# A change to a kernel

A Trainium2 kernel in Tile. Each change is traced through the code before it is run; then its result is given, and at the end why.

## The inputs

From the reference program:

~~~python
kernel_name = 'mk_adj_preln_d4_adj_256_105b7a'
~~~

The reference program's inputs, by name, type and shape:

~~~text
x: float32 [16, 1024, 256]
adj: int32 [1024, 1024]
L0_gnn_W: float32 [256, 256]
L0_gnn_a: float32 [512, 1]
L1_gnn_W: float32 [256, 256]
L1_gnn_a: float32 [512, 1]
L2_gnn_w_qkv: float32 [256, 768]
L2_gnn_ln1_g: float32 [256]
L2_gnn_ln1_b: float32 [256]
L2_gnn_ln2_g: float32 [256]
L2_gnn_ln2_b: float32 [256]
L2_gnn_w1: float32 [256, 256]
L2_gnn_b1: float32 [256]
L2_gnn_w2: float32 [256, 256]
L2_gnn_b2: float32 [256]
L3_gnn_W: float32 [4, 256, 64]
L3_gnn_a: float32 [4, 128]
~~~

## The kernel

This version passes the check below. Parts that the changes do not touch are left out, as marked.

~~~python
import heapq
import itertools
from collections import defaultdict
from contextlib import ExitStack
import concourse.bass as bass
import concourse.tile as tile
from concourse import mybir
from concourse.masks import make_identity
from concourse._compat import with_exitstack
F32 = mybir.dt.float32
BF16 = mybir.dt.bfloat16
U8 = mybir.dt.uint8
I32 = mybir.dt.int32
AF = mybir.ActivationFunctionType
ALU = mybir.AluOpType
AX = mybir.AxisListType
PSUM = bass.MemoryType.PSUM
P = 128
MASKED = -(2.0**100)
START = 3.0e38
EPS = 1e-5
H2 = 8
GAT_HIGH, GAT_LOW = 2.0**45, 2.0**-45
INV_HIGH, INV_LOW = 2.0**80, 2.0**-90
def rows(w):
    return w.rearrange("(k p) f -> p k f", p=P)
def flat(a):
    return a.rearrange("f o -> (f o)")
def one_row(v):
    return v.rearrange("(o f) -> o f", o=1)
def general_path(tc, x, adj, l0_w, l0_a, l1_w, l1_a, w_qkv, ln1_g, ln1_b, ln2_g, ln2_b, w1, b1, w2, b2, l3_w, l3_a, out):
    nc = tc.nc
    B, N, C = x.shape
    NT, KC, HALF = N // P, C // P, 512
    NH, TH = N // HALF, HALF // P
    D2 = C // H2
    SCALE2 = 1.0 / float(D2) ** 0.5
    H3, _, HS3 = l3_w.shape
    with ExitStack() as ctx:
        const = ctx.enter_context(tc.tile_pool(name="g_const", bufs=1))
        state = ctx.enter_context(tc.tile_pool(name="g_state", bufs=1))
        work = ctx.enter_context(tc.tile_pool(name="g_work", bufs=2))
        small = ctx.enter_context(tc.tile_pool(name="g_small", bufs=2))
        ps_sc = ctx.enter_context(tc.tile_pool(name="g_ps_sc", bufs=2, space=PSUM))
        ps_tp = ctx.enter_context(tc.tile_pool(name="g_ps_tp", bufs=2, space=PSUM))
        ps_mm = ctx.enter_context(tc.tile_pool(name="g_ps_mm", bufs=2, space=PSUM))
        ident = const.tile([P, P], F32, name="g_ident")
        make_identity(nc, ident)
        minus_half = const.tile([P, NT], F32, name="g_minus_half")
        nc.vector.memset(minus_half, -0.5)
        def spread(v, name):
            t = const.tile([P, v.shape[0]], F32, name=name)
            nc.scalar.dma_start(out=t, in_=one_row(v).to_broadcast([P, v.shape[0]]))
            return t
        def gat_weights(w_heads, a1s, a2s, name):
            heads = len(w_heads)
            hs = C // heads
            wx = const.tile([P, KC, C + heads], F32, name=f"{name}_wx")
            wd = const.tile([P, KC, heads], F32, name=f"{name}_wd")
            for h in range(heads):
                nc.scalar.dma_start(out=wx[:, :, h * hs : (h + 1) * hs], in_=rows(w_heads[h]))
            for h in range(heads):
                for a, to in ((a1s[h], wx[:, :, C + h]), (a2s[h], wd[:, :, h])):
                    ab = work.tile([P, hs], F32, tag="ab", name="g_ab")
                    nc.scalar.dma_start(out=ab, in_=one_row(a).to_broadcast([P, hs]))
                    for k in range(KC):
                        scr = work.tile([P, hs], F32, tag="ab", name="g_scr")
                        nc.vector.scalar_tensor_tensor(
                            scr, wx[:, k, h * hs : (h + 1) * hs], 1.0, ab, ALU.mult, ALU.mult,
                            accum_out=to[:, k : k + 1],
                        )
            return wx, wd
# ... lines 73 to 78 left out
        mask_nz = const.tile([P, NT, N], BF16, name="g_mask_nz")
        mask_pos = const.tile([P, NT, N], BF16, name="g_mask_pos")
        for t in range(NT):
            at = work.tile([P, N], I32, tag="u", name="g_at")
# ... lines 83 to 85 left out
        qkv_sb = const.tile([P, KC, 3 * C], F32, name="g_qkv")
        nc.scalar.dma_start(out=qkv_sb, in_=rows(w_qkv))
        w1_sb = const.tile([P, KC, C], F32, name="g_w1")
        nc.scalar.dma_start(out=w1_sb, in_=rows(w1))
        w2_sb = const.tile([P, KC, C], F32, name="g_w2")
        nc.scalar.dma_start(out=w2_sb, in_=rows(w2))
        b1_sb = const.tile([P, KC, 1], F32, name="g_b1")
        nc.scalar.dma_start(out=b1_sb, in_=b1.rearrange("(k p o) -> p k o", p=P, o=1))
        g1_sb, be1_sb = spread(ln1_g, "g_g1"), spread(ln1_b, "g_be1")
        g2_sb, be2_sb = spread(ln2_g, "g_g2"), spread(ln2_b, "g_be2")
        b2_sb = spread(b2, "g_b2")
        def norm_stats(src):
            stats = small.tile([P, NT, 2], F32, tag="stats", name="g_stats")
            for t in range(NT):
                st = small.tile([P, 6], F32, tag="bn", name="g_st")
                nc.vector.bn_stats(st, src[:, t, :])
                nc.vector.bn_aggr(stats[:, t, :], st)
            r = small.tile([P, NT], F32, tag="rstd", name="g_rstd")
            nc.gpsimd.tensor_scalar(r, stats[:, :, 1], EPS, None, ALU.add)
            nc.gpsimd.tensor_tensor(r, r, minus_half, ALU.pow)
            return stats, r
        def transpose_rows(src, dst, t, func):
            tp = ps_tp.tile([P, KC, P], F32, tag="tp", name="g_tp")
            for k in range(KC):
                nc.tensor.transpose(tp[:, k, :], src[:, k * P : (k + 1) * P], ident)
            nc.scalar.activation(dst[:, :, t * P : (t + 1) * P], tp, func)
        def project(dst, lhsT, rhs):
            for k in range(KC):
                nc.tensor.matmul(dst, lhsT=lhsT[:, k, :], rhs=rhs[:, k, :], start=(k == 0), stop=(k == KC - 1))
        def layer_of(xb, layer):
# ... lines 116 to 123 left out
            hT = state.tile([P, KC, N], F32, tag="hT", name="g_hT")
            y = state.tile([P, NT, C], F32, tag="y", name="g_y")
            for t in range(NT):
                xn = work.tile([P, C], F32, tag="xn", name="g_xn")
# ... lines 128 to 131 left out
            if layer == 2:
                qT = state.tile([P, KC, N], F32, tag="qT", name="g_qT")
                kT = state.tile([P, KC, N], F32, tag="kT", name="g_kT")
                for m in range(2 * KC):
                    for n in range(NH):
                        cols = slice(n * HALF, (n + 1) * HALF)
                        pm = ps_mm.tile([P, HALF], F32, tag="mm", name="g_pm")
                        project(pm, qkv_sb[:, :, m * P : (m + 1) * P], hT[:, :, cols])
                        nc.scalar.copy((qT, kT)[m // KC][:, m % KC, cols], pm)
            v = state.tile([P, NT, C + H3], F32, tag="v", name="g_v")
            for t in range(NT):
                pm = ps_mm.tile([P, HALF], F32, tag="mm", name="g_pm")
                project(pm[:, :width], hT[:, :, t * P : (t + 1) * P], wx)
                nc.scalar.copy(v[:, t, :width], pm[:, :width])
            for h in range(heads):
                if layer != 2:
                    dps = ps_sc.tile([P, N], F32, tag="sc", name="g_dps")
# ... lines 149 to 155 left out
                    dst = work.tile([P, N], F32, tag="dst", name="g_dst")
                    nc.scalar.copy(dst, dps)
                for t in range(NT):
                    u = work.tile([P, N], F32, tag="u", name="g_u")
                    top = small.tile([P, 1], F32, tag="top", name="g_top")
                    neg = small.tile([P, 2], F32, tag="neg", name="g_neg")
                    total = small.tile([P, 1], F32, tag="total", name="g_total")
                    if layer == 2:
                        r0, k = (h * D2) % P, (h * D2) // P
                        sc = ps_sc.tile([P, N], F32, tag="sc", name="g_sc")
# ... lines 166 to 175 left out
                    else:
# ... lines 177 to 180 left out
                        t1 = work.tile([P, N], F32, tag="t1", name="g_t1")
# ... lines 182 to 186 left out
                    pT = work.tile([P, NT, P], F32, tag="pT", name="g_pT")
                    for n in range(NH):
                        tp = ps_tp.tile([P, TH, P], F32, tag="tp", name="g_tpp")
# ... lines 190 to 193 left out
                    av = ps_mm.tile([P, HALF], F32, tag="mm", name="g_av")
                    for j in range(NT):
                        nc.tensor.matmul(av[:, :hs], lhsT=pT[:, j, :], rhs=v[:, j, cols], start=(j == 0), stop=(j == NT - 1))
                    inv = small.tile([P, 1], F32, tag="inv", name="g_inv")
# ... lines 198 to 201 left out
                    else:
                        nc.vector.tensor_scalar(yt, av[:, :hs], inv, None, ALU.mult)
            if layer == 0:
                for t in range(NT):
                    nc.vector.scalar_tensor_tensor(xb[:, t, :], y[:, t, :], 0.0, xb[:, t, :], ALU.max, ALU.add)
            elif layer == 2:
                feed_forward(xb, y)
            else:
                for t in range(NT):
                    e = work.tile([P, C], F32, tag="xn", name="g_e")
                    nc.vector.tensor_scalar(e, y[:, t, :], 0.0, None, ALU.min)
                    nc.scalar.activation(e, e, AF.Exp)
                    nc.vector.scalar_tensor_tensor(e, y[:, t, :], 0.0, e, ALU.max, ALU.add)
                    nc.vector.scalar_tensor_tensor(xb[:, t, :], e, -1.0, xb[:, t, :], ALU.add, ALU.add)
        def feed_forward(xb, y):
            stats, r = norm_stats(y)
            xT = state.tile([P, KC, N], F32, tag="qT", name="g_xT")
            uT = state.tile([P, KC, N], F32, tag="kT", name="g_uT")
            for t in range(NT):
                yt = y[:, t, :]
                nc.vector.scalar_tensor_tensor(yt, yt, stats[:, t, 0:1], g1_sb, ALU.subtract, ALU.mult)
                nc.vector.scalar_tensor_tensor(yt, yt, r[:, t : t + 1], be1_sb, ALU.mult, ALU.add)
                transpose_rows(yt, xT, t, AF.Copy)
                nc.gpsimd.tensor_add(yt, yt, b2_sb)
            for m in range(KC):
                for n in range(NH):
                    cols = slice(n * HALF, (n + 1) * HALF)
                    pm = ps_mm.tile([P, HALF], F32, tag="mm", name="g_pm")
                    project(pm, w1_sb[:, :, m * P : (m + 1) * P], xT[:, :, cols])
                    nc.scalar.activation(uT[:, m, cols], pm, AF.Relu, bias=b1_sb[:, m, :])
            for t in range(NT):
                pm = ps_mm.tile([P, HALF], F32, tag="mm", name="g_pm")
                project(pm[:, :C], uT[:, :, t * P : (t + 1) * P], w2_sb)
                nc.vector.tensor_add(y[:, t, :], y[:, t, :], pm[:, :C])
            stats, r = norm_stats(y)
            for t in range(NT):
                yt, xt = y[:, t, :], xb[:, t, :]
                nc.vector.scalar_tensor_tensor(yt, yt, stats[:, t, 0:1], g2_sb, ALU.subtract, ALU.mult)
                nc.vector.scalar_tensor_tensor(yt, yt, r[:, t : t + 1], be2_sb, ALU.mult, ALU.add)
                nc.gpsimd.tensor_add(xt, xt, yt)
        with tc.For_i(0, B, 1) as b:
            xb = state.tile([P, NT, C], F32, tag="x", name="g_x")
            nc.sync.dma_start(out=xb, in_=x[bass.ds(b, 1)].rearrange("o (t p) c -> p (o t) c", p=P))
            for layer in range(4):
                layer_of(xb, layer)
            nc.sync.dma_start(out=out[bass.ds(b, 1)].rearrange("o (t p) c -> p (o t) c", p=P), in_=xb)
def fast_path(tc, bad, x, adj, l0_w, l0_a, l1_w, l1_a, w_qkv, ln1_g, ln1_b, ln2_g, ln2_b, w1, b1, w2, b2, l3_w, l3_a, out):
    nc = tc.nc
    B, N, C = x.shape
    assert B % 2 == 0 and B > 2
    NT, KC, HALF = N // P, C // P, 512
    NH, TH = N // HALF, HALF // P
    D2 = C // H2
    SCALE2 = 1.0 / float(D2) ** 0.5
    H3, _, HS3 = l3_w.shape
    ALPHA = {0: 0.01, 1: 0.2, 3: 0.2}
    HEADS = {0: 1, 1: 1, 2: H2, 3: H3}
    QUAD = P // D2
    ctx = ExitStack()
    with ctx:
        const = ctx.enter_context(tc.tile_pool(name="const", bufs=1))
        state = ctx.enter_context(tc.tile_pool(name="state", bufs=2))
        work = ctx.enter_context(tc.tile_pool(name="work", bufs=2))
        small = ctx.enter_context(tc.tile_pool(name="small", bufs=2))
        ps_sc = ctx.enter_context(tc.tile_pool(name="ps_sc", bufs=2, space=PSUM))
        ps_acc = ctx.enter_context(tc.tile_pool(name="ps_acc", bufs=2, space=PSUM))
        ps_mm = ctx.enter_context(tc.tile_pool(name="ps_mm", bufs=2, space=PSUM))
        ctx.enter_context(tc.manual_schedule())
        xs = {}
        def load_x(b):
            xs[b] = state.tile([P, NT, C], F32, tag="x", name=f"x{b}", bufs=3)
            nc.sync.dma_start(out=xs[b], in_=x[b].rearrange("(t p) c -> p t c", p=P))
        load_x(0)
        ident = const.tile([P, P], F32, name="ident")
        make_identity(nc, ident)
        ident_b = work.tile([P, P], BF16, tag="o", name="ident_b", bufs=2)
        nc.vector.tensor_copy(ident_b, ident)
        minus_half = const.tile([P, 1], F32, name="minus_half")
        nc.vector.memset(minus_half, -0.5)
        def spread(v, name):
            t = const.tile([P, v.shape[0]], F32, name=name)
            nc.scalar.dma_start(out=t, in_=one_row(v).to_broadcast([P, v.shape[0]]))
            return t
        def gat_weights(w_heads, a1s, a2s, alpha, name):
            heads = len(w_heads)
            hs = C // heads
            wx = const.tile([P, KC, C + 3 * heads], F32, name=f"{name}_wx")
            for h in range(heads):
                nc.scalar.dma_start(out=wx[:, :, h * hs : (h + 1) * hs], in_=rows(w_heads[h]))
            for h in range(heads):
                for a, uses in ((a1s[h], ((0, alpha - 1.0),)), (a2s[h], ((1, 1.0 - alpha), (2, alpha)))):
                    ab = work.tile([P, hs], F32, tag="xn", name="ab", bufs=3)
                    nc.scalar.dma_start(out=ab, in_=one_row(a).to_broadcast([P, hs]))
                    for part, factor in uses:
                        for k in range(KC):
                            col = C + part * heads + h
                            scr = work.tile([P, hs], F32, tag="xn", name="scr", bufs=3)
                            nc.vector.scalar_tensor_tensor(
                                scr, wx[:, k, h * hs : (h + 1) * hs], factor, ab, ALU.mult, ALU.mult,
                                accum_out=wx[:, k, col : col + 1],
                            )
            return wx
        wx0 = gat_weights([l0_w], [flat(l0_a[:C])], [flat(l0_a[C:])], ALPHA[0], "l0")
        mask_nz = const.tile([P, NT, N], U8, name="mask_nz")
        mask_pos = const.tile([P, NT, N], U8, name="mask_pos")
        degree = const.tile([P, 2, NT], F32, name="degree")
        for t in range(NT):
            edges = work.tile([P, N], I32, tag="p", name="edges", bufs=9)
            nc.sync.dma_start(out=edges, in_=adj[t * P : (t + 1) * P, :])
            for which, (op, mask) in enumerate(((ALU.not_equal, mask_nz), (ALU.is_gt, mask_pos))):
                m = work.tile([P, N], BF16, tag="p", name="m", bufs=9)
                nc.vector.tensor_scalar(m, edges, 0.0, 0.0, op, ALU.add, accum_out=degree[:, which, t : t + 1])
                tp = ps_mm.tile([P, NT, P], BF16, tag="mm", name="tp_mask")
                for j in range(NT):
                    nc.tensor.transpose(tp[:, j, :], m[:, j * P : (j + 1) * P], ident_b)
                nc.scalar.copy(mask[:, :, t * P : (t + 1) * P], tp)
        load_x(1)
        load_x(2)
        wx1 = gat_weights([l1_w], [flat(l1_a[:C])], [flat(l1_a[C:])], ALPHA[1], "l1")
        qkv_sb = const.tile([P, KC, 3 * C], F32, name="qkv_sb")
        nc.scalar.dma_start(out=qkv_sb, in_=rows(w_qkv))
        w1_sb = const.tile([P, KC, C], F32, name="w1_sb")
        nc.scalar.dma_start(out=w1_sb, in_=rows(w1))
        w2_sb = const.tile([P, KC, C], F32, name="w2_sb")
        nc.scalar.dma_start(out=w2_sb, in_=rows(w2))
        b1_sb = const.tile([P, KC, 1], F32, name="b1_sb")
        nc.scalar.dma_start(out=b1_sb, in_=b1.rearrange("(k p o) -> p k o", p=P, o=1))
        g1_sb, be1_sb = spread(ln1_g, "g1_sb"), spread(ln1_b, "be1_sb")
        g2_sb, be2_sb = spread(ln2_g, "g2_sb"), spread(ln2_b, "be2_sb")
        b2_sb = spread(b2, "b2_sb")
        wx3 = gat_weights(
            [l3_w[h] for h in range(H3)], [l3_a[h, :HS3] for h in range(H3)],
            [l3_a[h, HS3:] for h in range(H3)], ALPHA[3], "l3",
        )
        WX = {0: wx0, 1: wx1, 2: qkv_sb[:, :, 2 * C :], 3: wx3}
        gat_seen = const.tile([P, 2, 3 * B], F32, name="gat_seen")
        inv_seen = const.tile([P, 2, B], F32, name="inv_seen")
        stages_t = [const.tile([P, HALF], F32, name=f"turned{i}") for i in range(2)]
# ... lines 340 to 344 left out
        number = itertools.count()
        def later(delay, fn, pe=0.0, dve=0.0):
            heapq.heappush(queue, (clock[0] + delay, next(number), fn, pe, dve))
        def step():
            due_at, _, fn, pe, dve = heapq.heappop(queue)
            clock[0] = max(clock[0], due_at) + pe
            fn()
            return pe, dve
        def side_work(most_pe, most_dve):
            pe = dve = 0.0
            while queue and queue[0][0] <= clock[0] and pe < most_pe and dve < most_dve:
                more_pe, more_dve = step()
                pe, dve = pe + more_pe, dve + more_dve
        def chain(*steps):
            def link(i):
                delay, fn, pe, dve, free = steps[i]
                def run():
                    if free is not None and not free():
                        later(0.5, run, 0.0, 0.0)
                        return
                    fn()
                    if i + 1 < len(steps):
                        link(i + 1)
                later(delay * haste[0], run, pe, dve)
            link(0)
        haste = [1.0]
        class Ring:
            def __init__(self, bufs, make):
                self.bufs, self.make, self.open = bufs, make, []
            def free(self):
                return len(self.open) < self.bufs or not self.open[-self.bufs][0]
            def take(self):
                assert self.free()
                self.open.append([True])
                return self.make(), self.open[-1]
        rings = {
            "xn": Ring(3, lambda: work.tile([P, C], F32, tag="xn", name="xn", bufs=3)),
            "hT": Ring(4, lambda: state.tile([P, KC, HALF], F32, tag="hT", name="hT", bufs=4)),
        }
        class Stage:
            def __init__(self, layer, b):
                self.layer, self.b, self.ready, self.next = layer, b, False, None
                self.done = 0
                self.heads = HEADS[layer]
                self.hs = C // self.heads
                self.began = False
            def begin(self):
                if self.began:
                    return
                self.began = True
                L = self.layer
# ... lines 396 to 401 left out
                self.v = state.tile([P, NT, self.heads, self.hs + 1], F32, tag=f"v{place}", name="v", bufs=1)
                if L == 2:
                    self.qT = state.tile([P, KC, N], F32, tag="big", name="qT", bufs=4)
                    self.kT = state.tile([P, KC, N], F32, tag="big", name="kT", bufs=4)
                    self.inv = small.tile([P, NH * 2 * 2, TH, 2], F32, tag="inv2", name="inv2")
                    nc.gpsimd.memset(self.v[:, :, :, self.hs], 1.0)
                else:
                    self.e = small.tile([P, NT, 3 * self.heads], F32, tag="e", name="e", bufs=4)
                if L in (2, 3):
                    self.y = state.tile([P, NT, C], F32, tag="y", name="y")
        def stats_of(src):
            st = small.tile([P, 6], F32, tag="bn", name="st", bufs=3)
            nc.vector.bn_stats(st, src)
            stats = small.tile([P, 2], F32, tag="stats", name="stats", bufs=10)
            nc.vector.bn_aggr(stats, st)
            r = small.tile([P, 1], F32, tag="rstd", name="rstd", bufs=10)
            nc.gpsimd.tensor_scalar(r, stats[:, 1:2], EPS, None, ALU.add)
            nc.gpsimd.tensor_tensor(r, r, minus_half, ALU.pow)
            return stats[:, 0:1], r
        def affine(y, m, r, g, b):
            nc.scalar.activation(y, y, AF.Identity, scale=-1.0, bias=m)
            nc.vector.scalar_tensor_tensor(y, y, r, g, ALU.mult, ALU.mult)
            nc.gpsimd.tensor_tensor(y, b, y, ALU.subtract)
        def transpose_rows(src, dst, t, func, scale=1.0):
            tp = ps_mm.tile([P, KC, P], F32, tag="mm", name="tp")
            for k in range(KC):
                nc.tensor.transpose(tp[:, k, :], src[:, k * P : (k + 1) * P], ident)
            nc.scalar.activation(dst[:, :, t * P : (t + 1) * P], tp, func, scale=scale)
        def project(dst, lhsT, rhs):
            for k in range(KC):
                nc.tensor.matmul(dst, lhsT=lhsT[:, k, :], rhs=rhs[:, k, :], start=(k == 0), stop=(k == KC - 1))
        def way_in(s, t, delay):
            s.begin()
            box = {}
            def stats():
                box["m"], box["r"] = stats_of(xs[s.b][:, t, :])
            def norm():
                xn, box["xn_open"] = rings["xn"].take()
                box["xn"] = xn
                if s.layer in (0, 3):
                    nc.scalar.activation(xn, xs[s.b][:, t, :], AF.Identity, scale=-1.0, bias=box["m"])
                    return
                nc.vector.tensor_scalar(xn, xs[s.b][:, t, :], box["m"], box["r"], ALU.subtract, ALU.mult)
                if s.layer == 2:
                    nc.vector.tensor_scalar(s.y[:, t, :], xn, 0.0, None, ALU.max)
            n, i = t // TH, t % TH
            def turn():
                if i == 0:
                    s.hT[n], s.hT_open[n] = rings["hT"].take()
                transpose_rows(box["xn"], s.hT[n], i, AF.Relu, -1.0 if s.layer in (0, 3) else 1.0)
                box["xn_open"][0] = False
            def values():
                w = WX[s.layer]
                width = w.shape[2]
                pm = ps_mm.tile([P, HALF], F32, tag="mm", name="pm")
                project(pm[:, :width], s.hT[n][:, :, i * P : (i + 1) * P], w)
                heads = pm[:, :C].rearrange("p (h d) -> p h d", h=s.heads)
                if s.layer == 2:
                    nc.scalar.copy(s.v[:, t, :, : s.hs], heads)
                    return
                scale = s.e[:, t, 2 * s.heads :]
                if s.layer in (0, 3):
                    nc.scalar.activation(s.e[:, t, :], pm[:, C:width], AF.Exp, scale=box["r"])
                    both = small.tile([P, s.heads], F32, tag="both", name="both", bufs=3)
                    nc.vector.tensor_scalar(both, scale, box["r"], None, ALU.mult)
                    scale = both
                else:
                    nc.scalar.activation(s.e[:, t, :], pm[:, C:width], AF.Exp)
                if s.heads == 1:
                    nc.scalar.activation(s.v[:, t, 0, :C], pm[:, :C], AF.Identity, scale=scale)
                else:
                    nc.vector.tensor_tensor(
                        s.v[:, t, :, : s.hs], heads, scale.unsqueeze(2).to_broadcast([P, s.heads, s.hs]), ALU.mult
                    )
            def last():
                values()
                s.done += 1
                if s.layer == 2 and i == TH - 1:
                    for m in range(2 * KC):
                        later(0.5 * m, lambda m=m: queries_keys(s, m, n), 1.7)
                elif i == TH - 1:
                    s.hT_open[n][0] = False
                    if s.done == NT:
                        later(1.0, lambda: see_gat(s))
            chain(
                (delay, stats, 0.0, 0.6, None),
                (3.0, norm, 0.0, (0.0, 0.4, 0.7, 0.0)[s.layer], rings["xn"].free),
                (4.0, turn, 0.2, 0.0, rings["hT"].free if i == 0 else lambda: n in s.hT),
                (3.0, last, 0.9, 0.4 if s.layer == 3 else 0.0, lambda: s.done == t),
            )
        def queries_keys(s, m, n):
            cols = slice(n * HALF, (n + 1) * HALF)
            pm = ps_mm.tile([P, HALF], F32, tag="mm", name="pm")
            project(pm, qkv_sb[:, :, m * P : (m + 1) * P], s.hT[n])
            dst = (s.qT, s.kT)[m // KC][:, m % KC, cols]
            nc.scalar.copy(dst, pm)
            if m == 2 * KC - 1:
                s.hT_open[n][0] = False
                s.ready = n == NH - 1
        def see_gat(s):
            H = s.heads
            s.ready = True
            i = {0: 0, 1: B, 3: 2 * B}[s.layer] + s.b
            if H == 1:
                nc.gpsimd.tensor_copy(s.v[:, :, :, s.hs], s.e[:, :, 2 * H :])
            nc.vector.tensor_reduce(gat_seen[:, 0, i : i + 1], s.e, AX.XY, ALU.add)
            nc.vector.tensor_reduce(gat_seen[:, 1, i : i + 1], s.e[:, :, H : 2 * H], AX.XY, ALU.min)
        def gat_front(s, n, h, box):
            H = s.heads
            mask = mask_nz if s.layer == 0 else mask_pos
            cols = slice(n * HALF, (n + 1) * HALF)
            def spread_source():
                rp = ps_sc.tile([P, HALF], F32, tag="sc", name="rp")
                for i in range(TH):
                    nc.tensor.matmul(
                        rp[:, i * P : (i + 1) * P], lhsT=s.e[:, n * TH + i, h : h + 1].to_broadcast([P, P]),
                        rhs=ident, start=True, stop=True,
                    )
                box["r"] = work.tile([P, HALF], F32, tag="r", name="r", bufs=2)
                nc.scalar.copy(box["r"], rp)
            def weights(j):
                if j % 2 == 0:
                    box[j // 2] = work.tile([P, 2, HALF], F32, tag="p", name="p", bufs=9)
                nc.vector.scalar_tensor_tensor(
                    box[j // 2][:, j % 2, :], box["r"], s.e[:, j, H + h : H + h + 1], mask[:, j, cols], ALU.max, ALU.mult
                )
            return [spread_source] + [lambda j=j: weights(j) for j in range(NT)]
        def gat_back(s, n, h, box):
            def group(i, part, parts):
                if part == 0:
                    box["av"] = ps_acc.tile([P, HALF], F32, tag="acc", name="av")
                av = box["av"]
                each = NT // parts
                for j in range(part * each, (part + 1) * each):
                    nc.tensor.matmul(
                        av[:, : s.hs + 1], lhsT=box[j // 2][:, j % 2, i * P : (i + 1) * P], rhs=s.v[:, j, h, :],
                        start=(j == 0), stop=(j == NT - 1),
                    )
                if part == parts - 1:
                    gat_out(s, n * TH + i, h, av)
            parts = 2 if s.heads == 1 else 1
            return [lambda i=i, q=q: group(i, q, parts) for i in range(TH) for q in range(parts)]
        def gat_out(s, t, h, av):
            hs = s.hs
            inv = small.tile([P, 1], F32, tag="inv", name="inv", bufs=4)
            nc.vector.reciprocal(inv, av[:, hs : hs + 1])
            xt = xs[s.b][:, t, :]
            if s.layer == 0:
                o = work.tile([P, C], F32, tag="o", name="o", bufs=2)
# ... lines 551 to 553 left out
            elif s.layer == 1:
                ex = work.tile([P, C], F32, tag="o", name="ex", bufs=2)
                o = work.tile([P, C], F32, tag="o", name="o", bufs=2)
                nc.scalar.activation(ex, av[:, :C], AF.Exp, scale=inv)
                nc.scalar.activation(o, av[:, :C], AF.Relu, scale=inv)
                def add():
                    nc.vector.scalar_tensor_tensor(xt, ex, 1.0, xt, ALU.min, ALU.add)
                    nc.vector.scalar_tensor_tensor(xt, o, -1.0, xt, ALU.add, ALU.add)
                later(1.5, add, 0.0, 0.9)
                way_in(s.next, t, 3.0)
        def pair_sources(s, hp, hh):
            h = 2 * hp + hh
            rp = ps_sc.tile([P, N], F32, tag="sc", name="rp2")
            for i in range(NT):
                nc.tensor.matmul(
                    rp[:, i * P : (i + 1) * P], lhsT=s.e[:, i, h : h + 1].to_broadcast([P, P]), rhs=ident,
                    start=True, stop=True,
                )
            if hh == 0:
                s.r[hp] = state.tile([P, 2, N], F32, tag="big", name="r2", bufs=4)
            nc.scalar.copy(s.r[hp][:, hh, :], rp)
        def pair_front(s, hp, j, box):
            H = s.heads
            def weights():
                for hh in range(2):
                    col = H + 2 * hp + hh
                    p = s.p[hp, j, hh] = work.tile([P, N], F32, tag="p", name="p2", bufs=9)
                    nc.vector.scalar_tensor_tensor(
                        p, s.r[hp][:, hh, :], s.e[:, j, col : col + 1], mask_pos[:, j, :], ALU.max, ALU.mult
                    )
            return [weights]
        def pair_back(s, hp, j, box):
            H, hs = s.heads, s.hs
            W = P // (2 * NH)
            def both(matmul):
                for jj in (j // 2 * 2, j // 2 * 2 + 1):
                    for n in range(NH):
                        for hh in range(2):
                            matmul(jj, n, hh, 2 * hp + hh, s.p[hp, jj, hh][:, n * HALF : (n + 1) * HALF])
            def values():
                if j == 0:
                    s.acc = [ps_acc.tile([P, HALF], F32, tag="acc", name="acc2") for _ in range(NH)]
                both(lambda jj, n, hh, h, p: nc.tensor.matmul(
                    s.acc[n][hh * hs : (hh + 1) * hs, :], lhsT=s.v[:, jj, h, :hs], rhs=p,
                    start=(jj == 0), stop=(jj == NT - 1),
                ))
                if j == NT - 2:
                    for n in range(NH):
                        nc.scalar.copy(quarters(s)[:, n, :], s.acc[n])
            def totals():
                if j == 1:
                    s.sums = ps_sc.tile([P, 2, HALF], F32, tag="sc", name="sums")
                both(lambda jj, n, hh, h, p: nc.tensor.matmul(
                    s.sums[(2 * n + hh) * W : (2 * n + hh + 1) * W, 0, :],
                    lhsT=s.e[:, jj, 2 * H + h : 2 * H + h + 1].to_broadcast([P, W]), rhs=p,
                    start=(jj == 0), stop=(jj == NT - 1),
                ))
                if j == NT - 1:
                    pair_out(s, hp)
            return [totals if j % 2 else values]
        def quarters(s):
            return s.y.rearrange("p t c -> p (t c)").rearrange("p (f q) -> p f q", f=2 * NH)
        def pair_out(s, hp):
            hs = s.hs
            W = P // (2 * NH)
            y4 = quarters(s)
            sums = work.tile([P, HALF], F32, tag="elu", name="sums_sb", bufs=1)
            nc.scalar.copy(sums, s.sums[:, 0, :])
            inv = small.tile([P, TH, NH, 2], F32, tag="inv3", name="inv3")
            def turn_sums():
                tp = ps_mm.tile([P, TH, P], F32, tag="mm", name="tps")
                for i in range(TH):
                    nc.tensor.transpose(tp[:, i, :], sums[:, i * P : (i + 1) * P], ident)
                ends = tp.rearrange("p t (g w) -> p t g w", w=W)[:, :, :, 0]
                nc.vector.reciprocal(inv.rearrange("p t n h -> p t (n h)"), ends)
            later(2.0, turn_sums, 0.4, 0.2)
            for n in range(NH):
# ... lines 631 to 634 left out
                def turn(n=n, y3=y3, xo=xo):
                    tp = ps_mm.tile([P, TH, P], F32, tag="mm", name="tpv")
                    for i in range(TH):
                        nc.tensor.transpose(tp[:, i, :], y4[:, n, i * P : (i + 1) * P], ident)
                    nc.vector.tensor_tensor(
                        y3.rearrange("p t (h d) -> p t h d", h=2), tp.rearrange("p t (h d) -> p t h d", h=2),
                        inv[:, :, n, :].unsqueeze(3).to_broadcast([P, TH, 2, hs]), ALU.mult,
                    )
                    nc.gpsimd.tensor_scalar(xo, xo, -1.0, None, ALU.add)
                def power(ex=ex, y3=y3):
                    nc.scalar.activation(ex, y3, AF.Exp)
                def leave(n=n, ts=ts, ex=ex, y3=y3, xo=xo):
                    nc.vector.scalar_tensor_tensor(xo, y3, 0.0, xo, ALU.max, ALU.add)
                    nc.vector.scalar_tensor_tensor(xo, ex, 1.0, xo, ALU.min, ALU.add)
                    if hp == s.heads // 2 - 1:
                        for t0 in range(n * TH, (n + 1) * TH, TH // 2):
                            nc.sync.dma_start(
                                out=out[s.b, t0 * P : (t0 + TH // 2) * P, :].rearrange("(t p) c -> p t c", p=P),
                                in_=xs[s.b][:, t0 : t0 + TH // 2, :],
                            )
                        if n == NH - 1 and s.b + 3 < B:
                            load_x(s.b + 3)
                chain((3.0 + 1.5 * n, turn, 0.4, 0.7, None), (3.0, power, 0.0, 0.0, None), (3.0, leave, 0.0, 1.4, None))
        def dot_front(s, n, g, j, box):
            def scores():
                cols = slice(n * HALF, (n + 1) * HALF)
                scs = []
                for pair in range(QUAD // 2):
                    sc = ps_sc.tile([P, 2, HALF], F32, tag="sc", name="sc")
# ... lines 664 to 670 left out
                for pair, sc in enumerate(scs):
                    p = box[pair] = work.tile([P, 2, HALF], F32, tag="p", name="pe", bufs=9)
                    nc.scalar.activation(p, sc, AF.Exp, scale=SCALE2)
            def masked():
                m = mask_pos[:, j, n * HALF : (n + 1) * HALF].unsqueeze(1).to_broadcast([P, 2, HALF])
                for pair in range(QUAD // 2):
                    nc.vector.tensor_tensor(box[pair], box[pair], m, ALU.mult)
            return [scores, masked]
        def dot_back(s, n, g, j, box):
            def values():
                for pair in range(QUAD // 2):
                    if j == 0:
                        s.acc[pair] = ps_acc.tile([P, HALF], F32, tag="acc", name="acc")
# ... lines 684 to 693 left out
        def dot_out(s, n, g, pair, acc):
# ... lines 695 to 702 left out
            def turn():
                tp = ps_mm.tile([P, TH, P], F32, tag="mm", name="tpo")
                for i in range(TH):
                    nc.tensor.transpose(tp[:, i, :used], st[:used, i * P : (i + 1) * P], ident[:used, :used])
                halves = tp.rearrange("p t (hh d) -> p t hh d", hh=2)
                nc.vector.reciprocal(inv, halves[:, :, :, D2])
                z = work.tile([P, TH, 2, D2], F32, tag="z", name="z", bufs=2)
                nc.vector.tensor_tensor(
                    z, halves[:, :, :, :D2], inv.unsqueeze(3).to_broadcast([P, TH, 2, D2]), ALU.mult
                )
                yt = s.y[:, ts, c0 : c0 + 2 * D2]
                nc.gpsimd.tensor_add(yt, yt, z.rearrange("p t hh d -> p t (hh d)"))
            def see():
                nc.vector.tensor_reduce(inv_seen[:, 0, s.b : s.b + 1], s.inv, AX.XYZ, ALU.add)
                nc.vector.tensor_reduce(inv_seen[:, 1, s.b : s.b + 1], s.inv, AX.XYZ, ALU.min)
            def last():
                turn()
                s.turned += 1
                if s.turned % (KC * QUAD // 2) == 0:
                    feed_forward(s, n)
                    if n == NH - 1:
                        later(1.0, see, 0.0, 0.5)
            later(3.0, last, 0.4, 0.7)
        def feed_forward(s, n):
# ... lines 727 to 731 left out
                def stats(yt=yt, box=box):
                    box["m"], box["r"] = stats_of(yt)
                def norm(yt=yt, box=box):
                    affine(yt, box["m"], box["r"], g1_sb, be1_sb)
                def turn(yt=yt, i=i):
                    if i == 0:
                        T_of["x"], T_of["x_open"] = rings["hT"].take()
                    transpose_rows(yt, T_of["x"], i, AF.Copy)
                    nc.gpsimd.tensor_add(yt, yt, b2_sb)
                def turned(turn=turn):
                    turn()
                    T_of["turned"] += 1
                    if T_of["turned"] == TH:
                        chain((2.5, lambda: first(0), 1.7, 0.0, rings["hT"].free), (0.5, lambda: first(1), 1.7, 0.0, None))
# ... lines 746 to 749 left out
            def first(m):
                pm = ps_mm.tile([P, HALF], F32, tag="mm", name="pm")
                project(pm, w1_sb[:, :, m * P : (m + 1) * P], T_of["x"])
                if m == 0:
                    T_of["u"], T_of["u_open"] = rings["hT"].take()
                nc.scalar.activation(T_of["u"][:, m, :], pm, AF.Relu, bias=b1_sb[:, m, :])
                if m == KC - 1:
                    T_of["x_open"][0] = False
                    for i in range(TH):
                        finish(n * TH + i, i)
            def finish(t, i):
                box = {}
                def second():
                    yt = s.y[:, t, :]
                    pm = ps_mm.tile([P, HALF], F32, tag="mm", name="pm")
                    project(pm[:, :C], T_of["u"][:, :, i * P : (i + 1) * P], w2_sb)
                    nc.vector.tensor_add(yt, yt, pm[:, :C])
                    box["m"], box["r"] = stats_of(yt)
                    T_of["used"] = T_of.get("used", 0) + 1
                    if T_of["used"] == TH:
                        T_of["u_open"][0] = False
                def norm():
                    yt, xt = s.y[:, t, :], xs[s.b][:, t, :]
                    affine(yt, box["m"], box["r"], g2_sb, be2_sb)
                    nc.gpsimd.tensor_add(xt, xt, yt)
                    way_in(s.next, t, 3.0)
# ... lines 776 to 780 left out
        def keys_of(s):
            if s.layer == 2:
                return [(n, g, j) for n in range(NH) for g in range(KC) for j in range(NT)]
            if s.layer == 3:
                return [(hp, j) for hp in range(s.heads // 2) for j in range(NT)]
            return [(n, h) for n in range(NH) for h in range(s.heads)]
        order = [(0, 0), (0, 1), (1, 0), (1, 1)]
        for b in range(0, B, 2):
            order += [(2, b), (2, b + 1), (3, b), (0, b + 2), (3, b + 1), (0, b + 3), (1, b + 2), (1, b + 3)]
        sequence = [(by_key[key], k) for key in order if key in by_key for k in keys_of(by_key[key])]
        PARTS = {2: (dot_front, dot_back), 3: (pair_front, pair_back)}
        items = []
        for s, key in sequence:
            box = {}
            front, back = PARTS.get(s.layer, (gat_front, gat_back))
            items.append((s, key, front(s, *key, box), back(s, *key, box)))
        slots = [(i, fn) for i, (_, _, _, back) in enumerate(items) for fn in back]
        first_slot = {}
        for at_slot, (i, _) in enumerate(slots):
            first_slot.setdefault(i, at_slot)
        due, after = defaultdict(list), defaultdict(list)
        early = []
        for i, (s, key, front, _) in enumerate(items):
            first = first_slot[i]
            if s.layer == 2:
                due[first - 2].append((s, front[0]))
                after[first - 2].append((s, front[1]))
            elif s.layer == 3:
                hp, j = key
                if j == 0:
                    for hh in range(2):
                        due[first - 5 + 2 * hh].append((s, lambda s=s, hp=hp, hh=hh: pair_sources(s, hp, hh)))
                after[first - 3].append((s, front[0]))
            else:
                before = items[i - 1][0] if i else s
                lead = 0 if before.next is s else 3 if before.layer == 3 else 8
                for f, piece in enumerate(front):
                    slot = first - lead + f * lead // len(front)
                    (early if slot < 0 else due[slot]).append((s, piece))
        def settle(s):
            while not s.ready:
                assert queue
                step()
        for t in range(NT):
            way_in(by_key[0, 0], t, 1.0 * t)
        settle(by_key[0, 0])
        for s, piece in early:
            piece()
        opens = {}
        for (s, _, _, _), (after_it, _, _, _) in zip(items, items[1:]):
            if s is not after_it and after_it.layer == 0:
                opens[s] = after_it
        for at_slot, (i, fn) in enumerate(slots):
            s = items[i][0]
            if s in opens:
# ... lines 836 to 838 left out
            haste[0] = 0.6 if s.layer < 2 else 1.0
            for fs, piece in due[at_slot]:
                settle(fs)
                piece()
            fn()
            for fs, piece in after[at_slot]:
                settle(fs)
                piece()
            clock[0] += {2: 3.0, 3: 2.8}.get(s.layer, 1.75)
            if s.layer == 2:
# ... lines 849 to 855 left out
        checks = ((gat_seen[:, 0, :], GAT_HIGH, ALU.is_le), (gat_seen[:, 1, :], GAT_LOW, ALU.is_ge),
                  (inv_seen[:, 0, :], INV_HIGH, ALU.is_le), (inv_seen[:, 1, :], INV_LOW, ALU.is_ge),
                  (degree.rearrange("p w t -> p (w t)"), 1.0, ALU.is_ge))
        ok = const.tile([P, len(checks)], F32, name="ok")
        for i, (seen, bound, op) in enumerate(checks):
            held = small.tile([P, 3 * B], F32, tag="held", name="held")[:, : seen.shape[1]]
            nc.vector.tensor_scalar(held, seen, bound, None, op)
            nc.vector.tensor_reduce(ok[:, i : i + 1], held, AX.X, ALU.min)
        broken = const.tile([P, 2], F32, name="broken")
        nc.vector.tensor_reduce(broken[:, 0:1], ok, AX.X, ALU.min)
        nc.vector.tensor_scalar(broken[:, 0:1], broken[:, 0:1], -1.0, 1.0, ALU.mult, ALU.add)
        nc.vector.memset(broken[:, 1:2], 1.0)
        count = ps_mm.tile([P, HALF], F32, tag="mm", name="count")
        nc.tensor.matmul(count[:1, :1], lhsT=broken[:, 0:1], rhs=broken[:, 1:2], start=True, stop=True)
        nc.vector.tensor_copy(bad, count[:1, :1])
@with_exitstack
def kernel_body(ctx: ExitStack, tc: tile.TileContext, *args):
    nc = tc.nc
    flag = ctx.enter_context(tc.tile_pool(name="flag", bufs=1))
    bad = flag.tile([1, 1], I32, name="bad")
    fast_path(tc, bad, *args)
    found = nc.values_load(bad[0:1, 0:1], min_val=0, max_val=P)
    with tc.If(found > 0):
        general_path(tc, *args)
_INS = [
    "x", "adj", "L0_gnn_W", "L0_gnn_a", "L1_gnn_W", "L1_gnn_a", "L2_gnn_w_qkv", "L2_gnn_ln1_g",
    "L2_gnn_ln1_b", "L2_gnn_ln2_g", "L2_gnn_ln2_b", "L2_gnn_w1", "L2_gnn_b1", "L2_gnn_w2",
    "L2_gnn_b2", "L3_gnn_W", "L3_gnn_a",
]
def kernel(**inputs):
# ... lines 886 to 892 left out
    for name in _INS:
        a = _np.ascontiguousarray(inputs[name])
        arrays[f"in_{name}_dram"] = a
        args.append(nc.dram_tensor(f"in_{name}_dram", a.shape, _mybir.dt.from_np(a.dtype), kind="ExternalInput").ap())
    shape = inputs["x"].shape
    args.append(nc.dram_tensor("out_0_dram", shape, _mybir.dt.from_np(_np.dtype("float32")), kind="ExternalOutput").ap())
    with _tile.TileContext(nc) as tc:
# ... lines 900 to 903 left out
~~~

## The check

Each version is built for the chip and then run in the instruction-level simulator with its race detector on. The run must end, and the outputs must be finite and agree with the reference within bounds. A version can fail by a data race, a semaphore race, a deadlock, NaN or inf, wrong values, a read of memory that it has not written, or a refusal by the build. The simulator fills memory that was never written with NaN and refuses most reads of bytes that still belong to an earlier tile. Tile gives a tile its slot at its first write; tiles of one tag take their slots in the order in which the code first writes them, while other ready work may be reordered; a deadlock over slots is found when the kernel is built.

## Change 1, to the kernel above

~~~diff
--- before.py
+++ after.py
@@ -270,70 +270,77 @@
         xs = {}
         def load_x(b):
             xs[b] = state.tile([P, NT, C], F32, tag="x", name=f"x{b}", bufs=3)
-            nc.sync.dma_start(out=xs[b], in_=x[b].rearrange("(t p) c -> p t c", p=P))
+            for n in range(NH):
+                ts = slice(n * TH, (n + 1) * TH)
+                nc.sync.dma_start(out=xs[b][:, ts, :], in_=x[b, n * HALF : (n + 1) * HALF, :].rearrange("(t p) c -> p t c", p=P))
         load_x(0)
         ident = const.tile([P, P], F32, name="ident")
         make_identity(nc, ident)
-        ident_b = work.tile([P, P], BF16, tag="o", name="ident_b", bufs=2)
+        ident_b = const.tile([P, P], BF16, name="ident_b")
         nc.vector.tensor_copy(ident_b, ident)
         minus_half = const.tile([P, 1], F32, name="minus_half")
         nc.vector.memset(minus_half, -0.5)
         def spread(v, name):
             t = const.tile([P, v.shape[0]], F32, name=name)
-            nc.scalar.dma_start(out=t, in_=one_row(v).to_broadcast([P, v.shape[0]]))
+            nc.sync.dma_start(out=t, in_=one_row(v).to_broadcast([P, v.shape[0]]))
             return t
-        def gat_weights(w_heads, a1s, a2s, alpha, name):
+        def gat_weights(eng, w_heads, a, alpha, name):
             heads = len(w_heads)
             hs = C // heads
             wx = const.tile([P, KC, C + 3 * heads], F32, name=f"{name}_wx")
             for h in range(heads):
-                nc.scalar.dma_start(out=wx[:, :, h * hs : (h + 1) * hs], in_=rows(w_heads[h]))
-            for h in range(heads):
-                for a, uses in ((a1s[h], ((0, alpha - 1.0),)), (a2s[h], ((1, 1.0 - alpha), (2, alpha)))):
-                    ab = work.tile([P, hs], F32, tag="xn", name="ab", bufs=3)
-                    nc.scalar.dma_start(out=ab, in_=one_row(a).to_broadcast([P, hs]))
+                eng.dma_start(out=wx[:, :, h * hs : (h + 1) * hs], in_=rows(w_heads[h]))
+            ab = work.tile([P, 2 * C], F32, tag="p", name="ab", bufs=9)
+            eng.dma_start(out=ab, in_=one_row(a).to_broadcast([P, 2 * C]))
+            def fill(h):
+                for half, uses in ((0, ((0, alpha - 1.0),)), (1, ((1, 1.0 - alpha), (2, alpha)))):
                     for part, factor in uses:
                         for k in range(KC):
                             col = C + part * heads + h
-                            scr = work.tile([P, hs], F32, tag="xn", name="scr", bufs=3)
+                            scr = work.tile([P, HALF], F32, tag="elu", name="scr", bufs=1)
                             nc.vector.scalar_tensor_tensor(
-                                scr, wx[:, k, h * hs : (h + 1) * hs], factor, ab, ALU.mult, ALU.mult,
+                                scr[:, :hs], wx[:, k, h * hs : (h + 1) * hs], factor,
+                                ab[:, (2 * h + half) * hs : (2 * h + half + 1) * hs], ALU.mult, ALU.mult,
                                 accum_out=wx[:, k, col : col + 1],
                             )
-            return wx
-        wx0 = gat_weights([l0_w], [flat(l0_a[:C])], [flat(l0_a[C:])], ALPHA[0], "l0")
+            return wx, [lambda h=h: fill(h) for h in range(heads)]
+        wx0, fill0 = gat_weights(nc.scalar, [l0_w], flat(l0_a), ALPHA[0], "l0")
+        edges = [state.tile([P, 2, N], I32, tag="big", name="edges", bufs=4) for _ in range(NT // 2)]
+        for t in range(NT):
+            nc.sync.dma_start(out=edges[t // 2][:, t % 2, :], in_=adj[t * P : (t + 1) * P, :])
+        load_x(1)
+        wx1, fill1 = gat_weights(nc.sync, [l1_w], flat(l1_a), ALPHA[1], "l1")
+        wx3, fill3 = gat_weights(
+            nc.sync, [l3_w[h] for h in range(H3)], l3_a.rearrange("h a -> (h a)"), ALPHA[3], "l3"
+        )
+        qkv_sb = const.tile([P, KC, 3 * C], F32, name="qkv_sb")
+        nc.sync.dma_start(out=qkv_sb, in_=rows(w_qkv))
+        load_x(2)
+        w1_sb = const.tile([P, KC, C], F32, name="w1_sb")
+        nc.sync.dma_start(out=w1_sb, in_=rows(w1))
+        w2_sb = const.tile([P, KC, C], F32, name="w2_sb")
+        nc.sync.dma_start(out=w2_sb, in_=rows(w2))
+        b1_sb = const.tile([P, KC, 1], F32, name="b1_sb")
+        nc.sync.dma_start(out=b1_sb, in_=b1.rearrange("(k p o) -> p k o", p=P, o=1))
+        g1_sb, be1_sb = spread(ln1_g, "g1_sb"), spread(ln1_b, "be1_sb")
+        g2_sb, be2_sb = spread(ln2_g, "g2_sb"), spread(ln2_b, "be2_sb")
+        b2_sb = spread(b2, "b2_sb")
+        WX = {0: wx0, 1: wx1, 2: qkv_sb[:, :, 2 * C :], 3: wx3}
         mask_nz = const.tile([P, NT, N], U8, name="mask_nz")
         mask_pos = const.tile([P, NT, N], U8, name="mask_pos")
         degree = const.tile([P, 2, NT], F32, name="degree")
-        for t in range(NT):
-            edges = work.tile([P, N], I32, tag="p", name="edges", bufs=9)
-            nc.sync.dma_start(out=edges, in_=adj[t * P : (t + 1) * P, :])
-            for which, (op, mask) in enumerate(((ALU.not_equal, mask_nz), (ALU.is_gt, mask_pos))):
-                m = work.tile([P, N], BF16, tag="p", name="m", bufs=9)
-                nc.vector.tensor_scalar(m, edges, 0.0, 0.0, op, ALU.add, accum_out=degree[:, which, t : t + 1])
-                tp = ps_mm.tile([P, NT, P], BF16, tag="mm", name="tp_mask")
-                for j in range(NT):
-                    nc.tensor.transpose(tp[:, j, :], m[:, j * P : (j + 1) * P], ident_b)
-                nc.scalar.copy(mask[:, :, t * P : (t + 1) * P], tp)
-        load_x(1)
-        load_x(2)
-        wx1 = gat_weights([l1_w], [flat(l1_a[:C])], [flat(l1_a[C:])], ALPHA[1], "l1")
-        qkv_sb = const.tile([P, KC, 3 * C], F32, name="qkv_sb")
-        nc.scalar.dma_start(out=qkv_sb, in_=rows(w_qkv))
-        w1_sb = const.tile([P, KC, C], F32, name="w1_sb")
-        nc.scalar.dma_start(out=w1_sb, in_=rows(w1))
-        w2_sb = const.tile([P, KC, C], F32, name="w2_sb")
-        nc.scalar.dma_start(out=w2_sb, in_=rows(w2))
-        b1_sb = const.tile([P, KC, 1], F32, name="b1_sb")
-        nc.scalar.dma_start(out=b1_sb, in_=b1.rearrange("(k p o) -> p k o", p=P, o=1))
-        g1_sb, be1_sb = spread(ln1_g, "g1_sb"), spread(ln1_b, "be1_sb")
-        g2_sb, be2_sb = spread(ln2_g, "g2_sb"), spread(ln2_b, "be2_sb")
-        b2_sb = spread(b2, "b2_sb")
-        wx3 = gat_weights(
-            [l3_w[h] for h in range(H3)], [l3_a[h, :HS3] for h in range(H3)],
-            [l3_a[h, HS3:] for h in range(H3)], ALPHA[3], "l3",
-        )
-        WX = {0: wx0, 1: wx1, 2: qkv_sb[:, :, 2 * C :], 3: wx3}
+        MASKS = ((ALU.not_equal, mask_nz), (ALU.is_gt, mask_pos))
+        flags = state.tile([P, NT * C], F32, tag="y", name="flags").bitcast(BF16)
+        def mask_of(which, t):
+            op, mask = MASKS[which]
+            m = flags[:, (t % 4) * N : (t % 4 + 1) * N]
+            nc.vector.tensor_scalar(
+                m, edges[t // 2][:, t % 2, :], 0.0, 0.0, op, ALU.add, accum_out=degree[:, which, t : t + 1]
+            )
+            tp = ps_mm.tile([P, NT, P], BF16, tag="mm", name="tp_mask")
+            for j in range(NT):
+                nc.tensor.transpose(tp[:, j, :], m[:, j * P : (j + 1) * P], ident_b)
+            nc.scalar.copy(mask[:, :, t * P : (t + 1) * P], tp)
         gat_seen = const.tile([P, 2, 3 * B], F32, name="gat_seen")
         inv_seen = const.tile([P, 2, B], F32, name="inv_seen")
         stages_t = [const.tile([P, HALF], F32, name=f"turned{i}") for i in range(2)]
@@ -823,9 +830,19 @@
                 step()
         for t in range(NT):
             way_in(by_key[0, 0], t, 1.0 * t)
+        for piece in fill0:
+            piece()
         settle(by_key[0, 0])
+        for t in range(TH):
+            mask_of(0, t)
         for s, piece in early:
             piece()
+        for t in range(TH, NT):
+            mask_of(0, t)
+        for i, piece in enumerate(fill1 + fill3):
+            later(0.5 + 1.5 * i, piece, 0.6, 1.3)
+        for t in range(NT):
+            later(20.0 + 3.0 * t, lambda t=t: mask_of(1, t), 0.6, 1.3)
         opens = {}
         for (s, _, _, _), (after_it, _, _, _) in zip(items, items[1:]):
             if s is not after_it and after_it.layer == 0:
~~~

### Trace

1. The diff, hunk by hunk.
   - `load_x`: one DMA per x tile becomes NH DMAs over `ts` slices.
   - `ident_b`: moves from work tag "o" to `const`.
   - `spread` and most weight loads move to the sync queue.
   - `gat_weights`: one `ab` [P, 2C] in tag "p"; `scr` [P, HALF] in tag "elu"; the accumulated columns are deferred into `fill(h)`.
   - `edges`: NT//2 tiles [P, 2, N] I32 in tag "big" (bufs=4).
   - `flags`: one tile in tag "y" (bufs=2), bitcast to BF16; `mask_of(which, t)` uses it with `degree`, `ps_mm` and the masks.
   - Tail: fill0 before `settle`, `mask_of(0, 0..3)`, early pieces, `mask_of(0, 4..7)`, then fill1, fill3 and `mask_of(1, t)` through `later`.

2. Shapes. `tp_mask` [P, NT, P] BF16 and ps_sc's [P, N] F32 beside the other two PSUM pools fit N=1024, so NT=8, NH=2, TH=4. `pair_back` puts two heads of hs on 128 partitions: hs=64, and `quarters` splits NT·C into 4×512, so C=256, KC=2, H3=4.

3. `load_x`: n=0 writes t 0..3 from rows 0..511, and n=1 writes t 4..7 from rows 512..1023. Together they cover all eight rows of tiles, and every reader uses `xs[b]`, so Tile makes it wait on the DMA that writes the rows it reads. Closed.

4. `ab` indexing. For l3, `l3_a` [4, 128] flattened puts head h's a1 at 128h and a2 at 128h+64. The code reads `(2*h+half)*hs`: 128h and 128h+64. For l0/l1, hs=256 gives 0 and 256. Factors keep their pairs: half 0 with part 0, half 1 with parts 1 and 2. `scr[:, :hs]` is at most 256 of 512 columns. The inputs start at partition 0, so the quadrant hang named in the Trainium skill's VectorE page does not arise.

5. Is wx0 complete before use? `way_in` only pushes to the heap. `fill0` runs next, and `settle` first runs `values` after that. Closed by the order `for piece in fill0: piece()` then `settle`.

6. Are the early mask reads covered? Item 0 has first slot 0 and lead 8, with nine pieces at -8, -8, -7, ..., -1, all early. They read `mask_nz[:, j, 0:512]` for j=0..7. `mask_of(0, t)` writes all j for columns t·128..t·128+127, so t=0..3 covers exactly 0..511. Item 1 (n=1, first slot 8) starts at slot 0 and reads columns 512..1023, written by `mask_of(0, 4..7)` before the slot loop. Closed.

7. `flags`: NT·C·4 = 8192 bytes = 4096 BF16 = 4·1024. Slice t%4 at t=4 overwrites the slice of t=0 after its eight transposes; these are tile accesses, so Tile orders the write behind them. The output is BF16 in SBUF, the transposes give BF16 from BF16, and the evacuation is by ScalarE into SBUF U8, as before. `bitcast` on the tile is a new call; nothing printed contradicts it.

8. Tag "p", nine slots, in first-write order: ab0, ab1, ab3 (0, 1, 2); item 0's four p (3..6); item 1's four p (7..10). Index 9 can take ab0's slot: fill0 is already issued. Index 10 can take ab1's slot: it is first written at `weights(6)`, f=7, slot 7·8//9=6, while fill1 is due at +0.5 and the clock is past that after slot 0. Index 11 can take ab3's slot, or one of item 0's p, whose last readers are in slots 6 and 7. It belongs to (0,1) n=0, first slot 16, so slot 8. Could fill3 be unissued there? Its last piece is due at 0.5+1.5·4=6.5. Slot 8's first piece calls `settle` on (0,1), which pops in due order until `see_gat`. Its way_in is opened in left-out lines; a chain of 3+4+3 plus its delay at haste 0.6 puts the end at or beyond about 6, plus 1.0 for see_gat. Since the clock gains 1.75 per slot, and way_ins are opened during (0,0)'s slots, all fills precede it. The heap order closes this as far as printed.

9. fill1 against layer 1's `values`: these come after a `gat_out` from slot 1 on and several chain links; fill1 at +0.5 pops first. fill3 is far ahead of layer 3.

10. When is `mask_pos` first read? Item (1,0) n=0 has first slot 32, lead 8, so slot 24; clock at least +42. It needs columns 0..511, `mask_of(1, 0..3)`, due +20..+29. Side-work limits are left out, so can a backlog hold them? Slot 24 calls `settle` on (1,0), whose last row leaves at slot 15 (+26 or more). With a link chain near 7.8 and `later(1.0, see_gat)`, readiness is due after about +34, so the heap must pop everything due by +29 first. The layer 0 exit lines are left out, but the later stages cannot be due before their own input. Columns 512..1023 are needed from slot 32, clock at least +56, against +32..+41. Each slot's side work pops at least one due step if its limits are positive, and the masks are the oldest. Fifteen units remain; closed with some reliance on left-out limits.

11. Tag "big": four edges tiles fill all four slots. The next is qT of (2,0), written after row t=3 of layer 1 has left, at about slot 35 or later plus its chain; clock beyond +61, while `mask_of(1, 7)` is due at +41. kT follows. No wait points at later code under that count.

12. Tag "y": flags takes one slot, y of (2,0) the other. y of (2,1) reuses flags, but is written only after (1,1) outputs, slot 48 onwards, clock above +84. Flags' last use is near +41. Closed.

13. "elu", bufs=1: each `scr` is written by one DVE instruction and never read. `sums` of `pair_out` comes at layer 3, long after the last fill at +6.5. Its size remains HALF·4=2048 bytes.

14. Space. "p", "big", "y", "elu" keep their maximum sizes: 4096, 8192, 8192, 2048. Only `ident_b` adds 256 bytes per partition in `const`; "o" stays at 1024 per buffer for its other tiles. The full total cannot be formed, since the v places are left out. The growth is small, though a tight budget is conceivable.

15. `degree` is written for both `which` and all t; its only reader is the final check, after the slots. `ps_mm` in `mask_of` is taken, filled and evacuated in one call, so no half-open tile crosses another piece.

16. Weighing. No certain fault was found. The riskiest access is the first read of `mask_pos` at slot 24 with deferred writers; `settle(fs)` popping by due time closes it. Next is the reuse of ab1's slot in "p", closed by fill1 being due at +0.5, before index 10. What remains is the 256-byte growth and the unseen side-work limits. The forecast is that the version passes.

Verdict before the run: it passes the check (chance of passing: 81 in 100).

### Result

The version passed the check. It also gave the right result on a Trainium2 chip.

## Why change 1 passed

A near version read memory that it had not written, or went out of bounds:

~~~text
RuntimeError: Attempt to read data for sbuf tensor mask_nz_145 (id: 32) accessed memory that's uninitialized
~~~

From that version to this one:

~~~diff
--- before.py
+++ after.py
@@ -838,5 +838,7 @@
         for s, piece in early:
             piece()
-        for i, piece in enumerate(fill1 + [lambda t=t: mask_of(0, t) for t in range(TH, NT)] + fill3):
+        for t in range(TH, NT):
+            mask_of(0, t)
+        for i, piece in enumerate(fill1 + fill3):
             later(0.5 + 1.5 * i, piece, 0.6, 1.3)
         for t in range(NT):
~~~

The easiest break is the first read of the second half of `mask_nz`. Each one-head item has TH·2 = 8 back slots, so item 1 (n=1) has first slot 8. With lead 8, its pieces f=0 and f=1 both land in `due[0]`. That `weights(0)` reads `mask[:, 0, cols]` for columns 512..1023, which only `mask_of(0, 4)` to `mask_of(0, 7)` write.

Here `for t in range(TH, NT): mask_of(0, t)` runs directly, before the slot loop. The early pieces (n=0) need only columns 0..511, written by the first four calls.

The near version queued those four calls behind fill1, due at +2.0, +3.5, +5.0 and +6.5. At slot 0 the clock has not yet gained 1.75, and `settle(fs)` pops nothing because (0,0) is already ready. The read therefore comes before its writers in the code. The message names `mask_nz` as uninitialized; that `weights(0)` in slot 0 is the reader is likely, since the message names no pair.

The deciding rule comes from the code and the message: Tile can order a read only behind a write issued earlier, so the code must issue the mask write first.

The trace in hindsight. The forecast was right. Step 6 decided it: it put item 1 at slot 0 and closed the read with `mask_of(0, 4..7)` before the slot loop. Step 11 is loose in one number: "at about slot 35 or later" is a valid lower bound, but row t=3 of (1,0) leaves at 32+7 = slot 39, clock at least +68.25, so its conclusion only gains room. Steps 8 to 11 rested partly on left-out lines (layer 0's exit, the opening of later stages, the side-work limits), and step 14 on a total that could not be formed. The pass settles those doubts for the build and the simulator, and the chip gave the right result. Step 16 ranked `mask_pos` riskiest; the near run shows the tighter margin was on `mask_nz`.

To carry over. When set-up writes move into a time-ordered work queue, compute the slot of the first reader of each slice. Check that its writer is issued before that slot, since a settle on an already ready stage pops nothing.
